# A change to a kernel

A Trainium2 kernel in raw Bass. Each change is traced through the code before it is run; then its result is given, and at the end why.

## The inputs

From the reference program:

~~~python
kernel_name = 'mk_adaln_d1_jaxref_r8_51a8cb'
~~~

The reference program's inputs, by name, type and shape:

~~~text
L0_attn_hidden_states: float32 [4, 256, 256]
L0_attn_w_k: float32 [512, 256]
L0_attn_w_v: float32 [512, 256]
L0_attn_w_lmk: float32 [32, 256]
L0_attn_w_q_retr: float32 [32, 256]
L0_attn_w_q: float32 [2048, 256]
L0_attn_w_o: float32 [256, 2048]
L0_attn_g_chunk_norm: float32 [256]
L0_attn_g_k_norm: float32 [128]
L0_attn_g_pre_retr: float32 [256]
L0_attn_g_q_retr: float32 [32]
L0_attn_g_lmk: float32 [32]
L0_attn_g_pre: float32 [256]
L0_attn_g_q_norm: float32 [128]
L0_ffn_gate_w: float32 [8, 256]
L0_ffn_w1: float32 [8, 256, 176]
L0_ffn_w2: float32 [8, 176, 256]
L0_ffn_w3: float32 [8, 256, 176]
L0_ffn_sw1: float32 [256, 176]
L0_ffn_sw2: float32 [176, 256]
L0_ffn_sw3: float32 [256, 176]
L0_c: float32 [4, 256]
L0_wmod: float32 [256, 1536]
~~~

## The kernel

This version passes the check below. Parts that the changes do not touch are left out, as marked.

~~~python
from contextlib import ExitStack
import concourse.bass as bass
from concourse import mybir
F32 = mybir.dt.float32
F32R = mybir.dt.float32r
I32 = mybir.dt.int32
ALU = mybir.AluOpType
ACT = mybir.ActivationFunctionType
AX = mybir.AxisListType.X
P = 128
B = 4
L = 256
D = 256
KF = D // P
NT = L // P
# ... lines 16 to 19 left out
S = 32
# ... lines 21 to 30 left out
POOL_CONSTS = 29
# ... lines 32 to 35 left out
S_STEPS = 15
# ... lines 37 to 64 left out
def build(nc, x, xT, wq, wk, wv, wr, wl, wo, gains_d, gains_hd, gains_rd, gateT, cT, wmod, wffn, out):
    with ExitStack() as top:
        def sem(name):
            return top.enter_context(nc.semaphore(name))
        def sb(name, shape, dt=F32, ctx=top):
            return ctx.enter_context(nc.sbuf_tensor(name, shape, dt))
        ps = top.enter_context(nc.psum_tensor("banks", [P, 8, 512], F32))
        SA, SB = 2, 3
        R0, R1, R2 = 4, 5, 6
        OB = 7
# ... lines 75 to 85 left out
        statv = sb("statv", [P, KF, 2])
# ... lines 87 to 100 left out
        sq_all = sb("sq_all", [P, B, KF, L])
# ... lines 102 to 138 left out
        ld_x0, ld_x, ld_xT, ld_gain, ld_c, ld_mod_a, ld_mod_b, ld_k, ld_v, ld_q0, ld_q1, ld_o, ld_gate = (
            sem(n) for n in ("ld_x0", "ld_x", "ld_xT", "ld_gain", "ld_c", "ld_mod_a", "ld_mod_b", "ld_k", "ld_v", "ld_q0", "ld_q1", "ld_o",
# ... lines 141 to 143 left out
        pool_const, gains_ready, silu_steps, mod_product, mod_steps, bank_init, xn_steps = (
            sem(n) for n in ("pool_const", "gains_ready", "silu_steps", "mod_product", "mod_steps", "bank_init", "xn_steps"))
        wk_scaled, wv_scaled, wq_scaled_a, wq_scaled_v = (sem(n) for n in ("wk_scaled", "wv_scaled", "wq_scaled_a", "wq_scaled_v"))
        hT_prod, h_ready, h0_taken, hsq_ready, base_ready, stat_prod, rows_prod, s_steps = (
            sem(n) for n in ("hT_prod", "h_ready", "h0_taken", "hsq_ready", "base_ready", "stat_prod", "rows_prod", "s_steps"))
# ... lines 149 to 153 left out
        pe_retr = steps("pe_retr", ["lmean", "qrT", "scores"])
# ... lines 155 to 191 left out
        ring = [("R", v_kv, "rraw"), ("K0", a_kv, "ksq0"), ("K1", a_kv, "ksq1"), ("tx", v_x2, "xn1"), ("th", v_x2, "h1"),
                ("lmean", v_kv, "lsum"), ("qa0", a_q, "qa0"), ("qb0", a_q, "qb0"), ("qa1", a_q, "qa1"), ("ss0", v_q, "ss0"),
                ("qb1", a_q, "qb1"), ("qrT", v_retr, "lmkT"), ("tg", a_gate, "tanh"), ("kTa", a_kT, "a"), ("kTb", a_kT, "b"),
                ("ss1", v_q, "ss1"), ("qa2", a_q, "qa2"), ("qb2", a_q, "qb2"), ("scores", v_retr, "masked"), ("qa3", a_q, "qa3"),
# ... lines 196 to 199 left out
        def bank(name):
            return ps[:, ring_bank(name), :]
# ... lines 202 to 204 left out
        def _(sp):
# ... lines 206 to 214 left out
            sp.dma_start(xn[:, NT:B * NT, :], x[1:B, :, :].rearrange("b (t p) d -> p (b t) d", p=P)).then_inc(ld_x, 16)
# ... lines 216 to 240 left out
        def _(pool):
# ... lines 242 to 244 left out
            def const(ins):
                nonlocal n
                ins.then_inc(pool_const, 1)
                n += 1
                pool.wait_ge(pool_const, n)
# ... lines 250 to 269 left out
            assert n == POOL_CONSTS, n
# ... lines 271 to 315 left out
            pool.wait_ge(h_ready, KF * B)
# ... lines 317 to 334 left out
        def _(act):
# ... lines 336 to 344 left out
            act.wait_ge(h_ready, KF)
            act.activation(hcur[:, :, :], hT[:, :, 0, :], ACT.Copy).then_inc(h0_taken, 1)
            def h_squares(b):
                act.activation(sq_all[:, b, :, :], hT[:, :, b, :], ACT.Square).then_inc(hsq_ready, 1)
            h_squares(0)
# ... lines 350 to 364 left out
            def queries(b, o, u, m):
                name = f"{'ab'[m]}{u}"
                act.wait_ge(*pe_q.at(b, f"q{name}", o))
                act.wait_ge(*(pe_q.at(b, f"ss{u - 2}", o) if u > 1 else pe_q.at(b, f"ss{u + 2}", o - 1)))
                act.wait_ge(*pe_qk.at(b * HKV, "B", (o - 1) * HKV + u))
                src = bank(f"q{name}")[:, 0:2 * TQ].rearrange("p (h i q) -> p i h q", h=2, q=S)
                act.activation(q_sq[:, u % 2, :, 2 * m:2 * m + 2, :], src, ACT.Square).then_inc(*a_q.does(f"sq{name}"))
                act.activation(qT[:, u, :, 2 * m:2 * m + 2, :], src, ACT.Copy).then_inc(*a_q.does(f"q{name}"))
            def keys_T(b, o):
                act.wait_ge(*pe_qk.at(b * HKV, "B", (o - 1) * HKV + 3))
                for n, name in enumerate("ab"):
                    act.wait_ge(*pe_kT.at(b, f"kT{name}", o))
                    act.activation(kT[:, 2 * n:2 * n + 2, :], bank(f"kT{name}").rearrange("p (g l) -> p g l", l=L)[:, :, 0:TQ],
                                   ACT.Copy, scale=gqk[:, 0:1]).then_inc(*a_kT.does(name))
# ... lines 379 to 388 left out
            def probs_T(b, u):
                act.wait_ge(*pe_pv.at(b * HKV, "1", u - 1))
                for n, (bk, rows, c0, c1) in enumerate(((R0, P, 3, 7), (R2, TQ - P, 7, 10), (R1, TQ - P, 0, 3))):
                    act.wait_ge(*pe_pt.at(b * HKV, str(n), u))
                    act.activation(pt[0:rows, c0:c1, :].rearrange("p c r -> p (c r)"), ps[0:rows, bk, 0:(c1 - c0) * P],
                                   ACT.Copy).then_inc(*a_pt.does(str(n)))
            def outputs(b, u):
                act.wait_ge(*pe_o.at(b * HKV, "o", u - 2))
                for n, (bk, i0, i1) in enumerate(((R0, 3, 7), (R1, 0, 3))):
                    act.wait_ge(*pe_pv.at(b * HKV, str(n), u))
                    act.activation(ao[:, u % 2, i0:i1, :, :].rearrange("p i h q -> p (i h q)"), ps[:, bk, 0:(i1 - i0) * P],
# ... lines 400 to 404 left out
            def iteration(b, head, tail_):
                probs_T(b, 0)
                exps(b, 1)
                outputs(b, 0)
                if head:
                    key_tiles(b, 1)
                probs_T(b, 1)
                exps(b, 2)
                outputs(b, 1)
                if head:
                    for u, m in ((0, 0), (0, 1), (1, 0), (1, 1)):
                        queries(b, 1, u, m)
                if tail_:
                    gate_scores(b, -1)
                probs_T(b, 2)
                exps(b, 3)
                outputs(b, 2)
                if head:
                    keys_T(b, 1)
                    for u, m in ((2, 0), (2, 1)):
                        queries(b, 1, u, m)
                    retrieval(b, 1)
                    for u, m in ((3, 0), (3, 1)):
                        queries(b, 1, u, m)
                probs_T(b, 3)
                if head:
                    exps(b, 4)
                outputs(b, 3)
                if head:
                    value_tiles(b, 1)
            key_tiles(0, 0)
# ... lines 436 to 441 stand in the diff
            act.wait_ge(ld_v, 16)
            for k in range(KF):
# ... lines 444 to 452 stand in the diff
            with act.Fori(1, B - 1) as b:
                iteration(b, True, True)
            def w_high(i, count):
                act.wait_ge(ld_w[i], count)
                act.activation(w_hi[:, i, :, :], w_raw[:, i, :, :], ACT.Copy).then_inc(*f_whi.does("w"))
            def gate(t, o, i, first=False):
                act.wait_ge(*f_pe_h.at(t, "h", o))
                if not first:
                    act.wait_ge(*f_dve.at(t, "a", o - 2))
                act.activation(f_th[:, i, :], ps[:, 2, :], ACT.Tanh, scale=0.5).then_inc(*f_act.does("th"))
                act.wait_ge(*f_dve.at(t, "g", o))
                if not first:
                    act.wait_ge(*f_pe_y.at(t, "y", o - 2))
                    act.wait_ge(*f_glo.at(t, "lo", o - 2))
                act.activation(f_g_hi[:, i, :], f_g[:, i, :], ACT.Copy).then_inc(*f_ghi.does("hi"))
            w_high(0, 16)
            w_high(1, 16)
            iteration(B - 1, False, True)
            gate(0, 0, 0, True)
            gate(0, 1, 1, True)
            gate_scores(B - 1, 0)
            gate(2, 0, 0)
            act.wait_ge(*f_pe_y.at(2, "y"))
            w_high(0, 32)
            gate(3, 0, 1)
            gate(4, 0, 0)
            act.wait_ge(*f_pe_y.at(3, "y"))
            w_high(1, 32)
# ... lines 481 to 491 left out
        def _(dve):
# ... lines 493 to 507 left out
            for bk in (R1, R2):
                dve.memset(ps[:, bk, :], 0.0).then_inc(bank_init, 1)
# ... lines 510 to 519 left out
            def x_stats(t0, t1):
                for t in range(t0, t1):
                    xstep(dve.bn_stats(bn6[:, t, :], xn[:, t, :]), wait=t == t1 - 1)
                for t in range(t0, t1):
                    xstep(dve.bn_aggr(mv[:, t, :], bn6[:, t, :]), wait=t == t1 - 1)
            def x_scale(t0, t1):
                xstep(dve.tensor_scalar(var[:, t0:t1], mv[:, t0:t1, 1], EPS, None, ALU.add))
                rsqrt(lambda _, ins: xstep(ins), rstd[:, t0:t1], var[:, t0:t1])
            def x_normalise(t0, t1):
                for t in range(t0, t1):
                    xstep(dve.tensor_scalar(xn[:, t, :], xn[:, t, :], mv[:, t, 0:1], rstd[:, t:t + 1], ALU.subtract, ALU.mult), wait=False)
                    xn_done[t] = n
            def h(b, bk):
                dve.wait_ge(hT_prod, b + 1)
                for k in range(KF):
                    dve.tensor_scalar(hT[:, k, b, :], ps[:, bk, k * L:(k + 1) * L], modT[:, b, 2 + k:3 + k], modT[:, b, k:k + 1],
                                      ALU.mult, ALU.add).then_inc(h_ready, 1)
# ... lines 537 to 540 left out
                m += 1
                dve.wait_ge(mod_steps, m)
            def mod_take(n0, n1):
                mod(dve.tensor_scalar(modT[:, :, n0:n1].rearrange("p b n -> p n b"),
                                      ps[:, OB, n0 * B:n1 * B].rearrange("p (n b) -> p n b", b=B), 0.5, None, ALU.mult))
            dve.wait_ge(ld_x0, 16)
            x_stats(0, NT)
            dve.wait_ge(ld_gain, 48)
            dve.tensor_tensor(g_att[:, :], gd[:, 0, :], gd[:, 1, :], ALU.mult).then_inc(gains_ready, 1)
            dve.tensor_tensor(g_retr[:, :], gd[:, 0, :], gd[:, 2, :], ALU.mult).then_inc(gains_ready, 1)
            dve.tensor_tensor(g_sq[:, :], gd[:, 0, :], gd[:, 0, :], ALU.mult).then_inc(gains_ready, 1)
            dve.scalar_tensor_tensor(out=gqk[:, :], in0=ghd[:, 0:1], scalar=float(HD) ** -0.5, in1=ghd[:, 1:2],
                                     op0=ALU.mult, op1=ALU.mult).then_inc(gains_ready, 1)
            dve.scalar_tensor_tensor(out=grl[:, :], in0=grd[:, 0:1], scalar=float(RD) ** -0.5, in1=grd[:, 1:2],
                                     op0=ALU.mult, op1=ALU.mult).then_inc(gains_ready, 1)
            dve.memset(statv[:, :, 0:1], EPS / D).then_inc(gains_ready, 1)
            dve.wait_ge(gains_ready, 6)
            dve.tensor_scalar(statv[:, :, 1], g_sq[:, :], 1.0 / D, EPS / D, ALU.mult, ALU.add).then_inc(gains_ready, 1)
            x_scale(0, NT)
            x_normalise(0, NT)
            dve.wait_ge(mod_product, 4)
            mod_take(0, 4)
            mod(dve.tensor_scalar(modT[:, :, 2:4], modT[:, :, 2:4], 1.0, None, ALU.add))
            assert m == MOD_A_STEPS, m
            h(0, 0)
            ns = 0
            def sstep(ins):
                nonlocal ns
                ins.then_inc(s_steps, 1)
# ... lines 570 to 576 stand in the diff
                sstep(dve.tensor_copy(v.rearrange("p (b t) -> p b t", t=NT), tok[:, b0:b1, 1, :]))
                sstep(dve.tensor_scalar(epsT[:, b0:b1, :], tok[:, b0:b1, 1, :], EPS, None, ALU.mult))
                rsqrt(lambda _, ins: sstep(ins), tscale[:, b0:b1, :].rearrange("p b t -> p (b t)"), v)
                dve.wait_ge(rows_prod, group + 1)
                sstep(dve.tensor_copy(qeps[:, b0:b1, :].rearrange("p b (t m) -> p m b t", t=NT),
                                      ps[:, bk, 64:64 + (b1 - b0) * C].rearrange("p (m b t) -> p m b t", b=b1 - b0, t=NT)))
                assert ns == S_STEPS * (group + 1), ns
            def modulations():
                dve.wait_ge(mod_product, 12)
                mod_take(4, 12)
                mod(dve.tensor_scalar(modT[:, :, 8:10], modT[:, :, 8:10], 1.0, None, ALU.add))
                for n0 in (4, 10):
                    seg = modT[:, :, n0:n0 + 2]
                    mod(dve.tensor_scalar(gsgn[:, :, :], seg, 0.0, 2.0, ALU.is_ge, ALU.mult))
                    mod(dve.scalar_tensor_tensor(out=gabs[:, :, :], in0=gsgn[:, :, :], scalar=-1.0, in1=seg, op0=ALU.add, op1=ALU.mult))
# ... lines 592 to 603 stand in the diff
                    for k in range(KF):
                        dve.scalar_tensor_tensor(out=x2T[:, k, b, :], in0=hT[:, k, b, :], scalar=modT[:, b, 4 + k:5 + k],
                                                 in1=x2T[:, k, b, :], op0=ALU.mult, op1=ALU.add).then_inc(base_ready, 1)
            def retrieval_raw(b, o):
                dve.wait_ge(*pe_kv.at(b, "R", o))
# ... lines 609 to 614 stand in the diff
                dve.wait_ge(*pe_retr.at(b, "lmean", o - 1))
                step(v_kv, b, o, "lmn", dve.tensor_tensor(lmn[:, :, :], rraw[:, :, RD:2 * RD], stok[:, :].unsqueeze(2).broadcast_to([P, NT, RD]), ALU.mult),
                     wait=False)
            def key_sums(b, o, t):
                dve.wait_ge(*a_kv.at(b, f"ksq{t}", o))
                step(v_kv, b, o, f"kss{t}", dve.tensor_reduce(kss[:, t, :], squares[:, :].rearrange("p (g d) -> p g d", d=HD), AX, ALU.add),
                     wait=t == 1)
            def norms(b, o):
                dve.wait_ge(*pe_retr.at(b, "lmean", o))
                step(v_kv, b, o, "lsum", dve.tensor_copy(lsum[:, :], bank("lmean")[0:C, 0:RD]))
                step(v_kv, b, o, "lsq", dve.tensor_tensor(lsq[:, :], lsum[:, :], lsum[:, :], ALU.mult))
                step(v_kv, b, o, "lss", dve.tensor_reduce(lss[:, :], lsq[:, :], AX, ALU.add))
                step(v_kv, b, o, "nvl", dve.tensor_scalar(nv[0:C, NV - 1:NV], lss[:, :], 1.0 / RD, EPS, ALU.mult, ALU.add), wait=False)
                eT = epsT[:, bass.ds(b + o, 1), :].rearrange("p o t -> p (o t)")
                nvk = nv[:, 0:NT * HKV].rearrange("p (t g) -> p t g", t=NT)
                step(v_kv, b, o, "nvk", dve.scalar_tensor_tensor(out=nvk, in0=kss[:, :, :], scalar=1.0 / HD,
                                                                 in1=eT.unsqueeze(2).broadcast_to([P, NT, HKV]), op0=ALU.mult, op1=ALU.add), wait=False)
                step(v_kv, b, o, "nvr", dve.scalar_tensor_tensor(out=nv[:, NT * HKV:NT * HKV + NT], in0=rss[:, :], scalar=1.0 / RD, in1=eT,
                                                                 op0=ALU.mult, op1=ALU.add))
                dve.wait_ge(*g_kn.at(b, "1", o - 1))
                rsqrt(lambda i, ins: step(v_kv, b, o, f"nr.{i}", ins), nr[:, :], nv[:, :])
                dve.wait_ge(*pe_retr.at(b, "qrT", o - 1))
                step(v_kv, b, o, "rqn", dve.tensor_tensor(rqn[:, :, :], rraw[:, :, 0:RD],
                                                          nr[:, NT * HKV:NT * HKV + NT].unsqueeze(2).broadcast_to([P, NT, RD]), ALU.mult), wait=False)
                step(v_kv, b, o, "lnorm", dve.tensor_scalar(lnorm[:, :], lsum[:, :], nr[0:C, NV - 1:NV], None, ALU.mult), wait=False)
            def retrieval_T(b, o):
                dve.wait_ge(*pe_retr.at(b, "qrT", o))
                dve.wait_ge(*pe_retr.at(b, "scores", o - 1))
                step(v_retr, b, o, "qrT", dve.tensor_copy(
                    qrT[:, :, :, :], bank("qrT")[0:RD, S:L].rearrange("p (i q) -> p i q", q=S).unsqueeze(2).broadcast_to([RD, NI, G, S])), wait=False)
                step(v_retr, b, o, "lmkT", dve.tensor_scalar(lmkT[:, :], bank("qrT")[0:RD, L:L + C], grl[:, 0:1], None, ALU.mult), wait=False)
            def retrieval_max(b, o):
                dve.wait_ge(*pe_retr.at(b, "scores", o))
                step(v_retr, b, o, "masked", dve.tensor_tensor(rsc[:, :, :], bank("scores")[:, 0:NI * C].rearrange("p (i c) -> p i c", c=C),
# ... lines 649 to 656 left out
            def query_sums(b, o, u):
                dve.wait_ge(*pe_q.at(b, f"ss{u}", o))
                step(v_q, b, o, f"ss{u}", dve.scalar_tensor_tensor(
                    out=qvar[:, u, :], in0=bank(f"ss{u}")[:, 0:NI], scalar=1.0 / HD,
                    in1=qeps[:, bass.ds(b + o, 1), 1:C].rearrange("p o i -> p (o i)"), op0=ALU.mult, op1=ALU.add), wait=u == HKV - 1)
# ... lines 662 to 665 left out
            def scores(b, u):
                for name, bk, p0, p1 in (("A", SA, 0, PAIRS_A), ("B", SB, PAIRS_A, NPAIR)):
                    dve.wait_ge(*pe_qk.at(b * HKV, name, u))
                    src = ps[:, bk, 0:(p1 - p0) * S].rearrange("p (n k) -> p n k", k=S)
                    step(v_sc, b * HKV, u, f"max{name}", dve.tensor_reduce(smax[:, u % 2, p0:p1], src, AX, ALU.max))
                    dve.wait_ge(*pe_pt.at(b * HKV, "2", u - 2))
                    step(v_sc, b * HKV, u, f"sub{name}", dve.tensor_tensor(
                        d_sc[:, u % 2, p0 * S:p1 * S].rearrange("p (n k) -> p n k", k=S), src,
                        smax[:, u % 2, p0:p1].unsqueeze(2).broadcast_to([P, p1 - p0, S]), ALU.subtract), wait=False)
# ... lines 675 to 682 left out
            def x2(b, o):
# ... lines 684 to 690 left out
                for k in range(KF):
                    step(v_x2, b, o, f"x{k}", dve.scalar_tensor_tensor(
                        out=x2cur[:, k, S:L], in0=ps[:, OB, k * TQ:(k + 1) * TQ], scalar=mod_out[:, k:k + 1],
# ... lines 694 to 721 left out
                def g(name, ins, wait=True):
                    step(v_gate, b, o, name, ins, wait)
                dve.wait_ge(*a_gate.at(b, "tanh", o))
                g("sc", dve.tensor_scalar(gsc[:, :, :], gth[:, :, :], 0.5, 0.5, ALU.mult, ALU.add))
                for n, (score, gm, gx, gs) in enumerate(((gsc, gm1, gx1, gs1), (gsc2, gm2, gx2, gs2)), 1):
                    if n == 2:
                        g("sc2", dve.scalar_tensor_tensor(out=gsc2[:, :, :], in0=gs1[:, :, :], scalar=-4.0, in1=gsc[:, :, :],
                                                          op0=ALU.mult, op1=ALU.add))
                    g(f"m{n}", dve.tensor_reduce(gm[:, :], score[:, :, :], AX, ALU.max))
                    g(f"e{n}", dve.tensor_tensor(gk1[:, :, :], score[:, :, :], bc(gm), ALU.is_equal))
                    g(f"k{n}", dve.tensor_tensor(gk2[:, :, :], gk1[:, :, :], rank[:, :, :], ALU.mult))
                    g(f"x{n}", dve.tensor_reduce(gx[:, :], gk2[:, :, :], AX, ALU.max))
                    g(f"s{n}", dve.tensor_tensor(gs[:, :, :], gk2[:, :, :], bc(gx), ALU.is_equal))
                g("den", dve.scalar_tensor_tensor(out=gden[:, :], in0=gm1[:, :], scalar=1e-20, in1=gm2[:, :], op0=ALU.add, op1=ALU.add))
                g("rec", dve.reciprocal(grec[:, :], gden[:, :]), wait=False)
                g("sel", dve.tensor_tensor(gs1[:, :, :], gs1[:, :, :], gs2[:, :, :], ALU.add))
                g("num", dve.tensor_tensor(gsc2[:, :, :], gsc[:, :, :], gs1[:, :, :], ALU.mult))
                g("c", dve.scalar_tensor_tensor(out=cfull[:, :, 0:E], in0=gsc2[:, :, :], scalar=0.5 * ROUTED, in1=bc(grec), op0=ALU.mult, op1=ALU.mult))
                g("hi", dve.tensor_copy(c_hi[:, :, :], cfull[:, :, :]))
                dve.wait_ge(*pe_tail.at(b, "cT", o - 1))
                g("pad", dve.tensor_copy(cpad[:, :, 0:E + 1], c_hi[:, :, :].bitcast(F32)), wait=False)
                g("lo", dve.tensor_tensor(cpad[:, :, 32:32 + E + 1], cfull[:, :, :], c_hi[:, :, :].bitcast(F32), ALU.subtract), wait=False)
            def gate_T(b, o):
                dve.wait_ge(*pe_tail.at(b, "cT", o))
                step(v_gate, b, o, "cT", dve.tensor_scalar(cw[:, bass.ds(b + o, 1), :].rearrange("p o l -> p (o l)"), bank("tc")[0:64, 0:L],
                                                           1.0, None, ALU.mult), wait=False)
            def iteration(b, head, tail_):
                if tail_:
                    x2(b, -1)
# ... lines 751 to 756 stand in the diff
                        key_sums(b, 1, t)
                if tail_:
                    x2_norm(b, -1)
                scores(b, 2)
                if tail_:
                    h2(b, -1)
                if head:
                    norms(b, 1)
                weights(b, 2)
                if head:
                    query_sums(b, 1, 0)
                    retrieval_T(b, 1)
                scores(b, 3)
                if tail_:
                    gate(b, -1)
                weights(b, 3)
                if head:
                    query_sums(b, 1, 1)
                    retrieval_max(b, 1)
                    query_sums(b, 1, 2)
                    retrieval_sum(b, 1)
                if tail_:
                    gate_T(b, -1)
                if head:
                    scores(b, 4)
                    query_sums(b, 1, 3)
                    query_norms(b, 1)
                    weights(b, 4)
            def w_low(j, o, i):
# ... lines 786 to 811 stand in the diff
                iteration(b, True, True)
            for j in range(2):
                w_low(j, 0, j)
            iteration(B - 1, False, True)
            def gated(t, o, i, first=False, cb=0):
                dve.wait_ge(*f_act.at(t, "th", o))
                step(f_dve, t, o, "a", dve.scalar_tensor_tensor(out=f_a[:, i, :], in0=f_th[:, i, :], scalar=1.0, in1=ps[:, 2, :],
                                                                op0=ALU.add, op1=ALU.mult))
                dve.wait_ge(*f_pe_h.at(t, "u", o))
                step(f_dve, t, o, "b", dve.tensor_tensor(f_a[:, i, :], f_a[:, i, :], ps[:, 3, :], ALU.mult))
                dve.wait_ge(*f_pe_h.at(t, "c", o))
                if not first:
                    dve.wait_ge(*f_glo.at(t, "lo", o - 2))
                    dve.wait_ge(*f_ghi.at(t, "hi", o - 2))
                step(f_dve, t, o, "g", dve.tensor_tensor(f_g[:, i, :], f_a[:, i, :], ps[:, cb, :], ALU.mult), wait=False)
            x2(B - 1, 0)
            x2_norm(B - 1, 0)
            gated(0, 0, 0, True, R2)
            h2(B - 1, 0)
            gated(0, 1, 1, True, R2)
            gate(B - 1, 0)
            gate_T(B - 1, 0)
            gated(2, 0, 0)
            w_low(2, 0, 0)
            gated(3, 0, 1)
            gated(4, 0, 0)
            w_low(3, 0, 1)
            gated(5, 0, 1)
            with dve.Fori(1, (NJ - 1) // 2) as n:
# ... lines 841 to 846 left out
            for n in range(KF * 2):
                k, half = n % 2, n // 2
                dve.wait_ge(*f_pe_y.at(2 * NJ - 2 + half, "y"))
                for b in (2 * half, 2 * half + 1):
                    dve.scalar_tensor_tensor(out=f_out[:, k, b, :], in0=ps[:, 4 + n, (b % 2) * L:(b % 2 + 1) * L],
                                             scalar=modT[:, b, 10 + k:11 + k], in1=x2T[:, k, b, :], op0=ALU.mult, op1=ALU.add)\
                       .then_inc(f_fin, 1)
        @block.tensor
        def _(pe):
            for st in (pe_kv, pe_v, pe_kT, pe_retr, pe_q, pe_tail, pe_qk, pe_pt, pe_pv, pe_o, f_pe_h, f_pe_y):
                st.start(pe)
            def product(out_, pairs, start=True, stop=True):
                for n, (w, m) in enumerate(pairs):
                    ins = pe.matmul(out_, w, m, start=start and n == 0, stop=stop and n == len(pairs) - 1,
                                    skip_group_check=True)
                return ins
            def split(w_hi_, w_lo_, m_hi, m_lo):
                return [(w_hi_, m_hi), (w_hi_, m_lo), (w_lo_, m_hi)]
            last = {}
            def take(name, b, o):
                bk = ring_bank(name)
                if bk in last:
                    st, b0, step_, o0 = last[bk]
                    pe.wait_ge(*st.at(b0, step_, o0))
                _, st, step_ = ring[ring_names.index(name)]
                last[bk] = (st, b, step_, o)
                return ps[:, bk, :]
            def mod_products(n0, n1):
                for n in range(n0, n1):
                    product(ps[:, OB, n * B:(n + 1) * B], [(wmod_sb[:, k, n * P:(n + 1) * P], silu_c[:, k, :]) for k in range(KF)])\
                        .then_inc(mod_product, 1)
            def h_transposes(b, bk):
                pe.wait_ge(xn_steps, xn_done[b * NT + NT - 1])
                for k in range(KF):
# ... lines 881 to 893 stand in the diff
                for m in range(4):
                    c0 = 64 + m * (b1 - b0) * NT
                    ins = product(ps[:, bk, c0:c0 + (b1 - b0) * NT], [(pick[:, m, :], tok[:, b0:b1, 0, :])])
                ins.then_inc(rows_prod, 1)
            def idle(count):
                for _ in range(count):
                    pe.transpose(ps[:, R0, 0:P], ident[:, :], ident[:, :])
            pe.wait_ge(pool_const, 2)
            idle(WARM)
            pe.wait_ge(ld_mod_a, 16)
            pe.wait_ge(silu_steps, 2)
            mod_products(0, 4)
            idle(KEEP_WARM[0])
            h_transposes(0, 0)
            idle(KEEP_WARM[1])
            def project_kv(name, b, o, t, n0):
                bk = take(name, b, o)
                product(bk, [(hcur[:, k, t * P:(t + 1) * P], w_kv[:, k, n0:n0 + KVW]) for k in range(KF)])\
                    .then_inc(*(pe_kv if name[0] == "K" else pe_v).does(name))
            def retrieval(b, o):
                bk = take("R", b, o)
                if type(b) is int and b + o == 0:
                    pe.wait_ge(h0_taken, 1)
                else:
                    pe.wait_ge(*g_h.at(b, "h", o - 1))
                for t in range(NT):
                    ins = product(bk[:, t * 2 * RD:(t + 1) * 2 * RD], [(hcur[:, k, t * P:(t + 1) * P], w_kv[:, k, 2 * KVW:]) for k in range(KF)])
                ins.then_inc(*pe_kv.does("R"))
            def chunk_means(b, o):
                bk = take("lmean", b, o)
                pe.wait_ge(*v_kv.at(b, "lmn", o))
                product(bk[0:C, 0:RD], [(chunk_mean[:, t, :], lmn[:, t, :]) for t in range(NT)]).then_inc(*pe_retr.does("lmean"))
            def queries(b, o, u, m):
                bk = take(f"q{'ab'[m]}{u}", b, o)
                for hh in range(2):
                    h = u * G + 2 * m + hh
                    ins = product(bk[:, hh * TQ:(hh + 1) * TQ], [(w_q[:, k, h * HD:(h + 1) * HD], hcur[:, k, S:L]) for k in range(KF)])
                ins.then_inc(*pe_q.does(f"q{'ab'[m]}{u}"))
            def query_sums(b, o, u):
                bk = take(f"ss{u}", b, o)
                pe.wait_ge(*a_q.at(b, f"sqb{u}", o))
                for i in range(NI):
                    ins = product(bk[:, i:i + 1], [(q_sq[:, u % 2, i, :, :].rearrange("p h q -> p (h q)"), ones[:, :])])
                ins.then_inc(*pe_q.does(f"ss{u}"))
            def retrieval_T(b, o):
                bk = take("qrT", b, o)
                pe.wait_ge(*v_kv.at(b, "lnorm", o))
                for t in range(NT):
                    product(bk[0:RD, t * P:(t + 1) * P], [(rqn[:, t, :], ident[:, :])])
                product(bk[0:RD, L:L + C], [(lnorm[:, :], ident[0:C, 0:C])]).then_inc(*pe_retr.does("qrT"))
            def retrieval_scores(b, o):
                bk = take("scores", b, o)
                pe.wait_ge(*v_retr.at(b, "lmkT", o))
                for i in range(NI):
                    ins = product(bk[:, i * C:(i + 1) * C], [(qrT[:, i, :, :].rearrange("p h q -> p (h q)"), lmkT[:, :])])
                ins.then_inc(*pe_retr.does("scores"))
            def keys_T(b, o):
                for n, name in enumerate("ab"):
                    bk = take(f"kT{name}", b, o)
                    pe.wait_ge(*g_kn.at(b, "1", o))
                    for g in range(2):
                        for t, rows in ((0, P), (1, TQ - P)):
                            ins = pe.transpose(bk[:, g * L + t * P:g * L + t * P + rows],
                                               kraw[0:rows, t, (2 * n + g) * HD:(2 * n + g + 1) * HD], ident[0:rows, 0:rows])
                    ins.then_inc(*pe_kT.does(f"kT{name}"))
            def scores(b, u):
                o = u // HKV
                pe.wait_ge(*a_q.at(b, f"qb{u % HKV}", o))
                pe.wait_ge(*a_kT.at(b, "b", o))
                for name, bk, blocks in (("A", SA, BANK_A), ("B", SB, BANK_B)):
                    pe.wait_ge(*v_sc.at(b * HKV, f"sub{name}", u - 1))
                    for i in blocks:
                        c0 = (PAIR0[i] - PAIR0[blocks[0]]) * S
                        ins = product(ps[:, bk, c0:c0 + i * S], [(qT[:, u % HKV, i - 1, :, :].rearrange("p h q -> p (h q)"), kT[:, u % HKV, 0:i * S])])
                    ins.then_inc(*pe_qk.does(name))
            def transposes(b, u):
                pe.wait_ge(*g_pr.at(b * HKV, "p", u))
                pe.wait_ge(*v_w.at(b * HKV, "prob", u))
                for n, (bk, blocks, k0, (st, last_)) in enumerate((
                        (R0, range(4, 8), 0, (a_ao, "0")), (R2, range(5, 8), P, (a_pt, "1")), (R1, range(1, 4), 0, (a_ao, "1")))):
                    pe.wait_ge(*st.at(b * HKV, last_, u - 1))
                    for m, i in enumerate(blocks):
                        rows = min(P, i * S - k0)
                        c0 = PAIR0[i] * S + k0
                        ins = pe.transpose(ps[0:rows, bk, m * P:(m + 1) * P], d_sc[:, u % 2, c0:c0 + rows], ident[:, :])
                    ins.then_inc(*pe_pt.does(str(n)))
            def values(b, u):
# ... lines 981 to 983 left out
                product(ps[:, R0, :], [(v_sb[:, 0, d], pt[:, 3:7, :].rearrange("p c r -> p (c r)"))], stop=False)
                for m in range(3):
                    r = (m + 1) * S
                    ins = product(ps[:, R0, (m + 1) * P:(m + 2) * P], [(v_sb[0:r, 1, d], pt[0:r, 7 + m, :])], start=False)
                ins.then_inc(*pe_pv.does("0"))
                for m in range(3):
                    r = (m + 1) * S
                    ins = product(ps[:, R1, m * P:(m + 1) * P], [(v_sb[0:r, 0, d], pt[0:r, m, :])])
                ins.then_inc(*pe_pv.does("1"))
            def project(b, u):
# ... lines 994 to 996 left out
                for hh in range(G):
                    h = u * G + hh
                    for f in range(KF):
                        ins = product(ps[:, OB, f * TQ:(f + 1) * TQ], [(w_o[:, h, f * P:(f + 1) * P], ao[:, u % 2, :, hh, :])],
# ... lines 1001 to 1016 left out
            def tail_gate(b, o):
                bk = take("tg", b, o)
                pe.wait_ge(*v_x2.at(b, "h1", o))
                for t in range(NT):
                    ins = product(bk[:, t * E:(t + 1) * E], [(h2cur[:, k, t * P:(t + 1) * P], gate_sb[:, k, :]) for k in range(KF)])
                ins.then_inc(*pe_tail.does("gate"))
            def tail_c(b, o):
                bk = take("tc", b, o)
                pe.wait_ge(*v_gate.at(b, "lo", o))
                for t in range(NT):
                    ins = product(bk[0:64, t * P:(t + 1) * P], [(cpad[:, t, :], ident[:, :])])
                ins.then_inc(*pe_tail.does("cT"))
            def iteration(b, head, tail_):
                scores(b, 1)
# ... lines 1031 to 1039 left out
                scores(b, 2)
# ... lines 1041 to 1045 left out
                if head:
                    chunk_means(b, 1)
                    queries(b, 1, 0, 0)
                    queries(b, 1, 0, 1)
                    queries(b, 1, 1, 0)
                    query_sums(b, 1, 0)
                    queries(b, 1, 1, 1)
                    retrieval_T(b, 1)
                scores(b, 3)
                if tail_:
                    tail_gate(b, -1)
                transposes(b, 2)
                project(b, 1)
                values(b, 2)
                if head:
                    keys_T(b, 1)
                    query_sums(b, 1, 1)
                    queries(b, 1, 2, 0)
                    queries(b, 1, 2, 1)
                    retrieval_scores(b, 1)
                    queries(b, 1, 3, 0)
                    query_sums(b, 1, 2)
                    queries(b, 1, 3, 1)
                if tail_:
                    tail_c(b, -1)
                if head:
                    scores(b, 4)
                    query_sums(b, 1, 3)
                transposes(b, 3)
                project(b, 2)
                values(b, 3)
                if head:
                    project_kv("V0", b, 1, 0, KVW)
                    project_kv("V1", b, 1, 1, KVW)
                project(b, 3)
# ... lines 1081 to 1087 stand in the diff
            project_kv("K1", 0, 0, 1, 0)
            pe.wait_ge(wq_scaled_a, 1)
            pe.wait_ge(wq_scaled_v, 1)
            idle(KEEP_WARM[2])
            queries(0, 0, 0, 0)
            queries(0, 0, 0, 1)
            queries(0, 0, 1, 0)
# ... lines 1095 to 1131 stand in the diff
            for name in ("V0", "V1"):
                assert ring[ring_names.index(name)][1:] == (last[ring_bank(name)][0], last[ring_bank(name)][2])
            with pe.Fori(1, B - 1) as b:
                for bk in last:
                    last[bk] = (last[bk][0], b, last[bk][2], 0)
                iteration(b, True, True)
            for bk in last:
                last[bk] = (last[bk][0], B - 1, last[bk][2], 0)
            iteration(B - 1, False, True)
            def hidden(j, t, o, half, i, cb=0):
                pe.wait_ge(*f_whi.at(j, "w"))
                pe.wait_ge(*f_wlo.at(j, "w"))
                xh, xl = (a[:, :, 2 * half:2 * half + 2, :].rearrange("p k b l -> p k (b l)") for a in (f_x_hi, f_x_lo))
                for name, bk, w0, step_ in (("h", 2, 0, "a"), ("u", 3, 2, "b")):
                    pe.wait_ge(*f_dve.at(t, step_, o - 1))
                    product(ps[:, bk, :], [x_ for k in range(KF) for x_ in split(
                        w_hi[:, i, w0 + k, :], w_lo[:, i, w0 + k, :], xh[:, k, :], xl[:, k, :])]).then_inc(*f_pe_h.does(name))
                pe.wait_ge(*f_dve.at(t, "g", o - 1))
                product(ps[:, cb, :], [(w_hi[0:64, i, 6, :], cw[:, 2 * half:2 * half + 2, :].rearrange("p b l -> p (b l)"))])\
                    .then_inc(*f_pe_h.does("c"))
            def down(t, o, half, i, first=False, buf=None):
                buf = half if buf is None else buf
                pe.wait_ge(*f_ghi.at(t, "hi", o))
                pe.wait_ge(*f_glo.at(t, "lo", o))
                for f in range(KF):
                    ins = product(ps[:, 4 + 2 * half + f, :], split(w_hi[:, i, 4 + f, :], w_lo[:, i, 4 + f, :],
                                                                    f_g_hi[:, buf, :], f_g_lo[:, buf, :]), start=first)
                ins.then_inc(*f_pe_y.does("y"))
            pe.wait_ge(*g_keep.at(1, "lo"))
# ... lines 1161 to 1223 left out
~~~

## The check

Each version is built for the chip and then run in the instruction-level simulator with its race detector on. The run must end, and the outputs must be finite and agree with the reference within bounds. A version can fail by a data race, a semaphore race, a deadlock, NaN or inf, wrong values, a read of memory that it has not written, or a refusal by the build. The simulator fills memory that was never written with NaN and refuses most reads of bytes that still belong to an earlier tile.

## Change 1, to the kernel above

~~~diff
--- before.py
+++ after.py
@@ -436,6 +436,9 @@
             for u, m in ((0, 0), (0, 1), (1, 0), (1, 1)):
                 queries(0, 0, u, m)
             queries(0, 0, 2, 0)
+            for b in range(1, B):
+                act.wait_ge(h_ready, KF * (b + 1))
+                h_squares(b)
             retrieval(0, 0)
             queries(0, 0, 2, 1)
             keys_T(0, 0)
@@ -444,9 +447,6 @@
                 act.activation(w_kv[:, k, KVW:2 * KVW], w_kv[:, k, KVW:2 * KVW], ACT.Copy, scale=g_att[:, k:k + 1]).then_inc(wv_scaled, 1)
             for u, m in ((3, 0), (3, 1)):
                 queries(0, 0, u, m)
-            act.wait_ge(h_ready, KF * B)
-            for b in range(1, B):
-                h_squares(b)
             exps(0, 0)
             value_tiles(0, 0)
             iteration(0, True, False)
@@ -570,7 +570,7 @@
                 ns += 1
                 dve.wait_ge(s_steps, ns)
             def token_stats(b0, b1, bk, group):
-                dve.wait_ge(stat_prod, group + 1)
+                dve.wait_ge(stat_prod, b1)
                 sstep(dve.tensor_scalar(tok[:, b0:b1, :, :], ps[:, bk, 0:(b1 - b0) * 2 * NT].rearrange("p (b t s) -> p b s t", t=NT, s=2),
                                         EPS * EPS, None, ALU.add))
                 v = var[:, b0 * NT:b1 * NT]
@@ -592,12 +592,8 @@
                     mod(dve.tensor_scalar(gabs[:, :, :], gabs[:, :, :], 0.25, None, ALU.max))
                     mod(dve.scalar_tensor_tensor(out=seg, in0=gsgn[:, :, :], scalar=-1.0, in1=gabs[:, :, :], op0=ALU.add, op1=ALU.mult))
                 assert m == MOD_STEPS, m
-            dve.wait_ge(ld_x, 16)
-            x_stats(NT, B * NT)
             dve.wait_ge(ld_q0, 16)
             dve.tensor_scalar(w_q[:, 0, :], w_q[:, 0, :], gd[:, 0, 0:1], None, ALU.mult).then_inc(wq_scaled_v, 1)
-            token_stats(0, 1, SB, 0)
-            dve.wait_ge(pool_const, POOL_CONSTS)
             def residual():
                 dve.wait_ge(ld_xT, 16)
                 for b in range(B):
@@ -609,6 +605,7 @@
                 step(v_kv, b, o, "rraw", dve.tensor_copy(rraw[:, :, :], bank("R")[:, 0:NT * 2 * RD].rearrange("p (t r) -> p t r", t=NT)))
                 step(v_kv, b, o, "rsq", dve.tensor_tensor(rsq[:, :, :], rraw[:, :, 0:RD], rraw[:, :, 0:RD], ALU.mult))
                 step(v_kv, b, o, "rss", dve.tensor_reduce(rss[:, :], rsq[:, :, :], AX, ALU.add), wait=False)
+            def landmark_scale(b, o):
                 dve.wait_ge(*a_v.at(b, "v1", o - 1))
                 step(v_kv, b, o, "stok", dve.tensor_scalar(stok[:, :], tscale[:, bass.ds(b + o, 1), :].rearrange("p o t -> p (o t)"),
                                                            1.0, None, ALU.mult))
@@ -751,6 +748,7 @@
                 scores(b, 1)
                 if head:
                     retrieval_raw(b, 1)
+                    landmark_scale(b, 1)
                 weights(b, 1)
                 if head:
                     for t in range(NT):
@@ -786,26 +784,31 @@
                 dve.wait_ge(*f_whi.at(j, "w", o))
                 dve.tensor_tensor(w_lo[:, i, :, :], w_raw[:, i, 0:NW - 1, :], w_hi[:, i, 0:NW - 1, :].bitcast(F32), ALU.subtract)\
                    .then_inc(*f_wlo.does("w"))
+            dve.wait_ge(pool_const, POOL_CONSTS)
             retrieval_raw(0, 0)
+            token_stats(0, 1, SB, 0)
+            landmark_scale(0, 0)
             for t in range(NT):
                 key_sums(0, 0, t)
+            dve.wait_ge(ld_x, 16)
+            x_stats(NT, B * NT)
             norms(0, 0)
             query_sums(0, 0, 0)
+            x_scale(NT, B * NT)
             retrieval_T(0, 0)
+            x_normalise(NT, B * NT)
             query_sums(0, 0, 1)
+            for b in range(1, B):
+                h(b, R0 + b - 1)
             retrieval_max(0, 0)
-            x_scale(NT, B * NT)
             retrieval_sum(0, 0)
             query_sums(0, 0, 2)
-            modulations()
-            x_normalise(NT, B * NT)
+            token_stats(1, B, SA, 1)
             scores(0, 0)
             query_sums(0, 0, 3)
             query_norms(0, 0)
-            for b in range(1, B):
-                h(b, R0 + b - 1)
             weights(0, 0)
-            token_stats(1, B, OB, 1)
+            modulations()
             iteration(0, True, False)
             residual()
             with dve.Fori(1, B - 1) as b:
@@ -881,13 +884,11 @@
                     for t in range(NT):
                         ins = pe.transpose(ps[:, bk, k * L + t * P:k * L + (t + 1) * P], xn[:, b * NT + t, k * P:(k + 1) * P], ident[:, :])
                 ins.then_inc(hT_prod, 1)
-            def token_sums(b0, b1, bk):
-                pe.wait_ge(hsq_ready, b1)
+            def token_sums(b, bk, c0):
+                pe.wait_ge(hsq_ready, b + 1)
                 pe.wait_ge(gains_ready, GAINS)
-                for b in range(b0, b1):
-                    for t in range(NT):
-                        c0 = ((b - b0) * NT + t) * 2
-                        ins = product(ps[:, bk, c0:c0 + 2], [(sq_all[:, b, k, t * P:(t + 1) * P], statv[:, k, :]) for k in range(KF)])
+                for t in range(NT):
+                    ins = product(ps[:, bk, c0 + 2 * t:c0 + 2 * t + 2], [(sq_all[:, b, k, t * P:(t + 1) * P], statv[:, k, :]) for k in range(KF)])
                 ins.then_inc(stat_prod, 1)
             def token_rows(b0, b1, bk, group):
                 pe.wait_ge(s_steps, S_STEPS * group + 1)
@@ -1081,7 +1082,7 @@
             pe.wait_ge(wk_scaled, 3 * KF)
             pe.wait_ge(h_ready, KF)
             retrieval(0, 0)
-            token_sums(0, 1, SB)
+            token_sums(0, SB, 0)
             pe.wait_ge(pool_const, POOL_CONSTS)
             project_kv("K0", 0, 0, 0, 0)
             token_rows(0, 1, SB, 0)
@@ -1095,37 +1096,35 @@
             chunk_means(0, 0)
             query_sums(0, 0, 0)
             queries(0, 0, 1, 1)
+            pe.wait_ge(bank_init, 2)
+            for b in range(1, B):
+                h_transposes(b, R0 + b - 1)
+            retrieval_T(0, 0)
+            query_sums(0, 0, 1)
+            queries(0, 0, 2, 0)
+            token_sums(1, SA, 0)
+            retrieval_scores(0, 0)
+            queries(0, 0, 2, 1)
+            token_sums(2, SA, 2 * NT)
+            keys_T(0, 0)
+            queries(0, 0, 3, 0)
+            token_sums(3, SA, 4 * NT)
+            query_sums(0, 0, 2)
+            queries(0, 0, 3, 1)
+            token_rows(1, B, SA, 1)
+            pe.wait_ge(s_steps, 2 * S_STEPS)
+            scores(0, 0)
             pe.wait_ge(mod_steps, 1)
             pe.wait_ge(ld_mod_b, 16)
             mod_products(4, 6)
-            retrieval_T(0, 0)
-            query_sums(0, 0, 1)
-            queries(0, 0, 2, 0)
-            mod_products(6, 7)
-            retrieval_scores(0, 0)
-            queries(0, 0, 2, 1)
-            mod_products(7, 10)
-            keys_T(0, 0)
-            queries(0, 0, 3, 0)
-            mod_products(10, 12)
-            query_sums(0, 0, 2)
-            queries(0, 0, 3, 1)
-            pe.wait_ge(s_steps, S_STEPS)
-            scores(0, 0)
             query_sums(0, 0, 3)
-            for b in range(1, B):
-                if b == 2:
-                    pe.wait_ge(bank_init, 2)
-                h_transposes(b, R0 + b - 1)
             pe.wait_ge(wv_scaled, KF)
             project_kv("V0", 0, 0, 0, KVW)
+            mod_products(6, 9)
             project_kv("V1", 0, 0, 1, KVW)
+            mod_products(9, 12)
+            pe.wait_ge(h_ready, KF * B)
             pe.wait_ge(mod_steps, MOD_A_STEPS + 1)
-            token_sums(1, B, OB)
-            token_rows(1, B, OB, 1)
-            pe.wait_ge(h_ready, KF * B)
-            pe.wait_ge(s_steps, 2 * S_STEPS)
-            pe.wait_ge(bank_init, 2)
             pe.wait_ge(ld_o, 16)
             pe.wait_ge(ld_gate, 16)
             iteration(0, True, False)
~~~

### Trace

1. The diff, hunk by hunk.
 - ACT: `h_squares(b)` for b = 1..3 moves from before `exps(0, 0)` to after `queries(0, 0, 2, 0)`. The single wait `h_ready >= KF * B` becomes one wait per b. Touches `hT`, `sq_all`, `hsq_ready`.
 - DVE `token_stats`: the `stat_prod` wait goes from `group + 1` to `b1`.
 - DVE prologue: `ld_x`/`x_stats`, `token_stats(0, 1, SB, 0)` and the `pool_const` wait leave this place.
 - DVE `retrieval_raw` is split; the second half, with `stok` and `lmn`, becomes `landmark_scale`. `iteration` calls both.
 - DVE main prologue: reordered. `token_stats(1, B, ...)` moves from bank OB (7) to SA (2).
 - PE `token_sums`: one batch per call, with a column offset and one `stat_prod` increment each.
 - PE prologue: `token_sums(0, SB, 0)`; `h_transposes` for b = 1..3 moves ahead of `retrieval_T(0, 0)`; token sums are interleaved into SA; the modulation products come later.

2. ACT hunk. With KF = 256 // 128 = 2, the waits are `h_ready` >= 4, 6, 8 for b = 1, 2, 3. `h(b, bk)` adds 2 per batch, after h(0, 0) left 2. Each wait therefore covers exactly `hT[:, :, b, :]`. `sq_all[:, b, :, :]` has a separate slot per batch, so nothing is overwritten. The order is sound as long as DVE reaches `h`, which step 7 examines.

3. `stat_prod` count. PE now increments once per call: `token_sums(0, ...)` gives 1, then batches 1, 2, 3 give 2, 3, 4. The DVE waits are b1 = 1 for group 0 and b1 = B = 4 for group 1. Both demand every increment issued up to that point, so no partial count meets them.

4. Columns and banks of the new sums. NT = 2, and each batch writes 2 * NT = 4 columns: c0 = 0, 2 * NT = 4, 4 * NT = 8, giving columns 0..11 of SA. DVE reads `0:(b1 - b0) * 2 * NT` = 0:12, laid out b, t, s. `c0 + 2 * t` matches that layout. The row products start at column 64, with width 6 for each of 4 m, ending at 88; the DVE reads 64:64 + 3 * C. C is defined in a line left out, and both sides of this layout are unchanged. Do scores overwrite SA too early? `scores(0, 0)` follows `pe.wait_ge(s_steps, 2 * S_STEPS)` = 30, which is the end of group 1's DVE reads (`ns == S_STEPS * (group + 1)`). `token_rows(1, B, SA, 1)` waits for s_steps >= 16, the first group 1 step, so the read of columns 0..11 is finished before PE touches the bank again; DVE then waits for `rows_prod` >= 2 before reading. The Trainium skill says that two engines on one bank and quadrant at once collide, and these waits keep them apart.

5. `landmark_scale` and group 0. `stok` reads `tscale`, written by `token_stats(0, 1, SB, 0)`, which now directly precedes `landmark_scale(0, 0)`; `sstep` waits after each step. `retrieval_raw(0, 0)` reads bank R only after `pe_kv.at(b, "R", o)`. PE issues `retrieval(0, 0)`, `token_sums(0, SB, 0)`, `project_kv("K0", ...)`, then `token_rows(0, 1, SB, 0)`, which waits for s_steps >= 1. Does DVE reach that step without needing something later on PE? It needs R and `stat_prod` 1, both earlier on PE. The `pool_const` wait comes from Pool, and its shown const code waits only on itself. Then `project_kv("K1", ...)` follows and feeds `key_sums`. This part advances.

6. `norms(0, 0)` on DVE waits for `lmean`. PE's `chunk_means(0, 0)` waits for `v_kv` "lmn", written by `landmark_scale`. PE reaches it after queries (0,0), (0,1), (1,0). ACT drains those through `queries`, and its order there is unchanged. DVE then runs `query_sums(0, 0, 0)`, waiting for `pe_q` "ss0"; PE issues that next. Both sides pass. DVE continues to `x_scale(NT, B * NT)`, which uses `mv` from `x_stats`, already executed.

7. The next point on each queue. DVE's order is now:
 - `x_scale(NT, B * NT)`
 - `retrieval_T(0, 0)`
 - `x_normalise(NT, B * NT)`
 - `query_sums(0, 0, 1)`
 - `h(b, R0 + b - 1)` for b = 1..3

 PE's order is:
 - `queries(0, 0, 1, 1)`
 - `pe.wait_ge(bank_init, 2)`
 - `h_transposes(b, R0 + b - 1)` for b = 1..3
 - `retrieval_T(0, 0)`

 Do these two orders agree? DVE's `retrieval_T` begins with `dve.wait_ge(*pe_retr.at(b, "qrT", o))` at b = 0, o = 0. That step is signalled only by `.then_inc(*pe_retr.does("qrT"))` inside PE's `retrieval_T`, on the transpose of `lnorm`. PE must issue it, and it stands after the three `h_transposes`.

8. PE's `h_transposes(1, 5 - 1 = 4)` begins with `pe.wait_ge(xn_steps, xn_done[b * NT + NT - 1])`, index 3 for b = 1. `xn_done[t] = n` is set in `x_normalise`, after its `xstep` for tile t. Tile 3 belongs to `x_normalise(NT, B * NT)` = tiles 2..7, so the awaited value is the count after the second normalise step of that call. The printed `xn_steps` users are DVE's `x_stats`, `x_scale` and `x_normalise`. When DVE stands at `retrieval_T`, the count has reached the end of `x_scale`, which is at least two short of the target.

9. Could either wait be satisfied early? The `steps` helper is left out. `at(..., o - 1)` at trip 0 must pass at the start, so a priming amount is plausible, through `st.start(pe)`. `at(..., 0)`, however, is what guards DVE's read of `bank("qrT")`, and it would be no guard if it could pass before the first `does("qrT")`. The other two `pe_retr` steps do not help: "lmean" comes before "qrT" and "scores" after it. On the other side, the wait is a plain `wait_ge` on `xn_steps` with a count recorded at build time. The sequencer of each engine runs its own stream in order, so neither wait can be skipped.

10. The circle closes. PE holds at `h_transposes(1, R0)` for `x_normalise`; `x_normalise` stands behind DVE's `retrieval_T(0, 0)`; that holds for "qrT", which stands behind `h_transposes` on PE. ACT then stops at `h_ready >= 4` in the moved `h_squares` loop, and Pool at or before its `h_ready >= KF * B`. No engine left can raise `xn_steps` or "qrT". Before the change the pair was safe, because PE issued `retrieval_T(0, 0)` well before any `h_transposes` beyond batch 0.

11. Remaining places. `mod_products` still precede `modulations` in count: 4..6, 6..9, 9..12 total 12 increments. `modulations` now sits after `weights(0, 0)`, and its results are read by `residual` and later. PE's `mod_steps >= MOD_A_STEPS + 1` still follows the product into OB. These raise no earlier fault.

12. Weighing. The circular wait of steps 7 to 10 depends on program order alone, so it is met on every schedule, and no printed access ahead of it shows a race, bad value or unwritten read. The forecast is that the run stops in the prologue, with PE, DVE, ACT and Pool all waiting.

Verdict before the run: it deadlocks (chance of passing: 3 in 100).

### Result

The version deadlocked.

~~~text
DeadlockException: Deadlock detected!
simulate(): machine quiescent with 29 timeline(s) still parked — deadlock:
  core 0 I-1365: parked on SemWait { wait: SyncWait { sync_type: semaphore, id: 138, ant_name: Some("pe_retr"), wait_mode: sem_ge_imm, wait_value: Some(5), wait_reg: None }, receive_overhead_ns: 11 }
  core 0 I-180: parked on SemWait { wait: SyncWait { sync_type: semaphore, id: 142, ant_name: Some("v_retr"), wait_mode: sem_ge_imm, wait_value: Some(14), wait_reg: None }, receive_overhead_ns: 8 }
  core 0 I-2846: parked on SemWait { wait: SyncWait { sync_type: semaphore, id: 122, ant_name: Some("xn_steps"), wait_mode: sem_ge_imm, wait_value: Some(44), wait_reg: None }, receive_overhead_ns: 29 }
  core 0 I-397: parked on SemWait { wait: SyncWait { sync_type: semaphore, id: 139, ant_name: Some("pe_q"), wait_mode: sem_ge_imm, wait_value: Some(19), wait_reg: None }, receive_overhead_ns: 4 }
  core 0 I-81: parked on SemWait { wait: SyncWait { sync_type: 
~~~

## Trying a fix

Step 10 found this circle: `xn_steps` >= 44 is its `h_transposes(1, R0)` wait, DVE leaving 42, and `pe_retr` >= 5 is likely its "qrT" wait. DVE must raise 44 before waiting; moving `x_normalise` keeps PE's new order. The message is cut at the fifth wait.

~~~diff
--- before.py
+++ after.py
@@ -796,6 +796,6 @@
             query_sums(0, 0, 0)
             x_scale(NT, B * NT)
+            x_normalise(NT, B * NT)
             retrieval_T(0, 0)
-            x_normalise(NT, B * NT)
             query_sums(0, 0, 1)
             for b in range(1, B):
~~~

`x_normalise` waits for nothing from PE, so 44 is reached, `h_transposes` run and "qrT" follows. Later, `h`, the squares, the token sums and `retrieval_scores` meet in one order on PE, ACT and DVE. No count changes. The hidden risk is `modulations`, now behind `h`: a left-out reader of `modT` on Pool that leaned on `h_ready` would race. ring_bank and the left-out waits also stay unseen, so the odds are good but not certain. Chance of passing: 82 in 100.

The patched version passed the check.

The run confirms that putting `x_normalise` ahead of `retrieval_T(0, 0)` on DVE cures the circle; the patched version was not run on a chip. "DVE must raise 44 before waiting" is too strong: PE's `retrieval_T(0, 0)` ahead of the `h_transposes` loop would also open it. DVE's `retrieval_T` can no longer run before the six normalise steps. The forecast's `modT` reader on Pool was a guess at left-out lines.

## Why change 1 failed

Each stream executes in order, so two waits never end when each needs an increment that stands behind the other; this comes from the code. Before the change, PE issued `retrieval_T(0, 0)` ahead of the later `h_transposes`, as DVE had it ahead of `x_normalise`. A chip would hang too; the Trainium skill's page on debugging hangs names unsatisfiable waits as a usual cause (not run).

The trace in hindsight. Steps 7 and 8 decided it; the real cause was reached.

False in step 10: "ACT then stops at `h_ready >= 4` in the moved `h_squares` loop". ACT stops earlier, in `queries(0, 0, 2, 0)`, whose PE product follows the blocked `h_transposes`; I-397 on `pe_q` is likely that wait.

False in step 11: "4..6, 6..9, 9..12 total 12 increments". They total 2 + 3 + 3 = 8, and reach 12 only with `mod_products(0, 4)`.

Step 9 rested on the left-out `steps` helper; the parked `pe_retr` wait, likely the "qrT" one, supports that it is not met early. Step 10's Pool position rested on left-out lines and stays open.

To carry over. When work is reordered on any engine's stream, list the waits and increments of the engines concerned in issue order. For each wait, check that the increments it needs can be issued without first passing a wait that depends, directly or through further engines, on an increment standing behind this wait.
